# A change to a kernel

A Trainium2 kernel in raw Bass. Each change is traced through the code before it is run; then its result is given, and at the end why.

## The inputs

The reference program's inputs, by name, type and shape:

~~~text
x: float32 [2, 256, 96, 96]
L0_conv_w_a: float32 [9, 256, 3, 3]
L0_conv_w_b: float32 [9, 256, 3, 3]
L0_conv_w_c: float32 [9, 256, 3, 3]
L0_conv_w_d: float32 [9, 256, 3, 3]
L0_conv_w_proj: float32 [256, 1280, 1, 1]
L0_conv_b_proj: float32 [256]
L0_conv_gn_gamma: float32 [256]
L0_conv_gn_beta: float32 [256]
L0_ffn_router_w: float32 [8, 256]
L0_ffn_w1: float32 [8, 256, 256]
L0_ffn_b1: float32 [8, 256]
L0_ffn_w2: float32 [8, 256, 256]
L0_ffn_b2: float32 [8, 256]
~~~

## The kernel

This version passes the check below. Parts that the changes do not touch are left out, as marked.

~~~python
from contextlib import ExitStack
import numpy as np
import concourse.bass as bass
from concourse import mybir
ALU = mybir.AluOpType
ACT = mybir.ActivationFunctionType
AX = mybir.AxisListType
F32 = mybir.dt.float32
F32R = mybir.dt.float32r
F16 = mybir.dt.float16
I32 = mybir.dt.int32
ds = bass.ds
IMAGES, C, H, W = 2, 256, 96, 96
CC = C // 128
PIX = H * W
# ... lines 16 to 19 left out
RT = 48
# ... lines 21 to 24 left out
R = 4
T = R * W
# ... lines 27 to 34 left out
CLASSES = 16
UNITS1 = 16
STEPS = UNITS1 + 3 * CLASSES
# ... lines 38 to 41 left out
E = 8
TC = 384
TT = TC // 128
TP = 2 * TT
CPAIRS = PIX // (2 * TC)
# ... lines 47 to 49 left out
HELD = 3
# ... lines 51 to 55 left out
S = 256
CAP = PIX + S
ETILES = PIX * TOP // S + E
STREAM = IMAGES * ETILES
XC = C + 4
MARK = C
# ... lines 62 to 72 stand in the diff
    return (np.asarray(values)[None, :] == np.arange(n)[:, None]).astype(np.float16)
def pixel_codes():
    y, x = np.divmod(np.arange(PIX), W)
# ... lines 76 to 108 left out
KIN = (112, 120, 108, 128)
# ... lines 110 to 137 left out
def build(nc, a):
    with ExitStack() as ctx:
        def sbuf(on, name, shape, dt=F32):
            return on.enter_context(nc.sbuf_tensor(name, shape, dt))
        def psum(on, name, shape, dt=F32):
            return on.enter_context(nc.psum_tensor(name, shape, dt))
        def sem(name):
            return ctx.enter_context(nc.semaphore(name))
        def sems(names):
            return [sem(n) for n in names.split()]
# ... lines 148 to 150 left out
        xs_dram = nc.dram_tensor("expert_in", [XROWS, XC], F32).ap()
        ys_dram = nc.dram_tensor("expert_out", [TOP * TOKENS + IMAGES * 2 * E * S, C], F32).ap()
        w_dram = nc.dram_tensor("expert_weights", [2, 128, E, 2, CC * C], F32).ap()
# ... lines 154 to 166 left out
        before = sbuf(ctx, "before", [128, 2, 128], F16)
# ... lines 168 to 190 left out
        with ExitStack() as r1:
            r_res = sbuf(r1, "r_res", [128, TP, C])
# ... lines 193 to 195 left out
            r_rstd = sbuf(r1, "r_rstd", [128, 2, TP])
            r_more = sbuf(r1, "r_more", [128, 2, TP])
            r_nmr = sbuf(r1, "r_nmr", [128, 2, TP])
# ... lines 199 to 209 left out
        with ExitStack() as r1:
# ... lines 211 to 217 left out
            with ExitStack() as r2:
                ones = sbuf(r2, "ones", [128, 128])
            rows_st = sbuf(r1, "rows_st", [W, 2, R, 2, C], F16)
            xc_hi = sbuf(r1, "xc_hi", [128, 2, CC, T], F32R)
            xc_lo = sbuf(r1, "xc_lo", [128, 2, CC, T], F32R)
            g_rows = sbuf(r1, "g_rows", [W, 2, R, 3, NB, 3 * TAPS])
            stats = sbuf(r1, "stats", [128, 2, 4, 6])
            mv = sbuf(r1, "mv", [128, 2, 4, 2])
            std = sbuf(r1, "std", [128, 2, 4])
# ... lines 227 to 235 stand in the diff
            bias_parts0 = sbuf(r1, "bias_parts0", [128, 2, ETILES, E])
        r_ln = sbuf(ctx, "r_ln", [128, HELD, TP, XC])
# ... lines 238 to 241 left out
        conv = ExitStack()
        patches = sbuf(conv, "patches", [128, RING, 8 * 2 * C], F16)
        bands = sbuf(conv, "bands", [128, 2, 2, 2 * HALF], F16)
        cat_hi = sbuf(conv, "cat_hi", [128, 2, CC, 2 * HALF], F32R)
        cat_lo = sbuf(conv, "cat_lo", [128, 2, CC, 2 * HALF], F32R)
# ... lines 247 to 252 stand in the diff
        filt_t = sbuf(conv, "filt_t", [KF, PIX], F16)
        sel = sbuf(conv, "sel", [KF, NB, 9, 128], F16)
        conv.close()
        w1_now = sbuf(ctx, "w1_now", [128, 2, 2, CC, C], F32R)
        e_x = sbuf(ctx, "e_x", [128, EX, S // 128, XC])
        w1 = sbuf(ctx, "w1", [128, E, 2, CC * C], F32R)
        sbuf(ctx, "to_y_acc", [128, 416], mybir.dt.uint8)
        e_act = sbuf(ctx, "e_act", [128, 2, CC, S])
# ... lines 261 to 277 left out
        w2 = sbuf(ctx, "w2", [128, E, 2, CC * C], F32R)
# ... lines 279 to 305 left out
        ident_in, bias_in, first_in, consts_in, phase_left, phase_entered = sems(
            "ident_in bias_in first_in consts_in phase_left phase_entered")
        w_loaded, wp_loaded, w_hi_done, w_lo_done, pads_zeroed = sems(
            "w_loaded wp_loaded w_hi_done w_lo_done pads_zeroed")
        x_loaded = sems("x_loaded0 x_loaded1")
        rows_stored = sems("rows_stored0 rows_stored1")
        tok_ready, mv_done, std_done, rstd_done, nmr_done = sems(
            "tok_ready mv_done std_done rstd_done nmr_done")
        xn_done, rows_hi_done, rows_done, ch_ready, xc_hi_done, xc_done = sems(
            "xn_done rows_hi_done rows_done ch_ready xc_hi_done xc_done")
        product_ready, product_kept, taps_centre, taps_near, taps_added = sems(
            "product_ready product_kept taps_centre taps_near taps_added")
        c_consts_in, shift_loaded = sems("c_consts_in shift_loaded")
        f_taken, f_max, f_dve, f_sub, f_exp, f_hi_done, f_split, ft_copied = sems(
            "f_taken f_max f_dve f_sub f_exp f_hi_done f_split ft_copied")
        band_ready, band_hi_done, band_done = sems("band_ready band_hi_done band_done")
        out_ready, cat_hi_done, cat_done, proj_done, y_added = sems(
            "out_ready cat_hi_done cat_done proj_done y_added")
        y_stored = sem("y_stored")
        patch_loaded = sems("patch_loaded0 patch_loaded1 patch_loaded2")
        patch_pooled = sems("patch_pooled0 patch_pooled1 patch_pooled2")
        gn_dve, gn_act, gn_pe = sems("gn_dve gn_act gn_pe")
        r_loaded = sems("r_loaded0 r_loaded1 r_loaded2")
        r_stored = sems("r_stored0 r_stored1")
        r_relu, r_x1, r_tok, r_kept, r_stat, r_moment, r_dev, r_rst, r_factor, r_lnd, r_resd = sems(
            "r_relu r_x1 r_tok r_kept r_stat r_moment r_dev r_rst r_factor r_lnd r_resd")
        r_read, r_picked, r_eith, r_ranked, r_based, r_spread, r_placed = sems(
            "r_read r_picked r_eith r_ranked r_based r_spread r_placed")
        rs_ready, rs_done = sems("rs_ready rs_done")
        r_scattered = sems("r_scattered0 r_scattered1 r_scattered2")
        ws_loaded, ws_hi, ws_lo, ws_stored = sems("ws_loaded ws_hi ws_lo ws_stored")
        y_pooled, filled, tabled, started = sems("y_pooled filled tabled started")
        w_loaded_1, w_loaded_2, b2_loaded = sems("w_loaded_1 w_loaded_2 b2_loaded")
        b1_steps, gate_exp, gate_steps, gate_done = sems("b1_steps gate_exp gate_steps gate_done")
        e_loaded = sems("e_loaded0 e_loaded1 e_loaded2")
        e_turned, e_hi_done, e_lo_done, e_used, w_ready, w_hi_ready, e_first, e_act_done = sems(
            "e_turned e_hi_done e_lo_done e_used w_ready w_hi_ready e_first e_act_done")
        h_hi_done, h_lo_done, e_second, e_out_done = sems("h_hi_done h_lo_done e_second e_out_done")
        e_scattered = sems("e_scattered0 e_scattered1 e_scattered2 e_scattered3")
        o_loaded = sems("o_loaded0 o_loaded1 o_loaded2 o_loaded3")
        res_loaded = sem("res_loaded")
        o_first, o_summed, o_turned, o_copied = sems("o_first o_summed o_turned o_copied")
        o_stored = sems("o_stored0 o_stored1")
# ... lines 349 to 364 left out
        def after(eng, signal, count):
            if count > 0:
                eng.wait_ge(signal, count)
# ... lines 368 to 407 left out
        def kind(s):
            return 0 if s < UNITS1 else 1 + (s - UNITS1) % 3
        def strip(s):
            return s // 2, s % 2
        def grid(s):
            return (s - UNITS1) // 3 // 4, (s - UNITS1) // 3 % 4
        def parts(s):
            return 3 if kind(s) == 3 else 2
        def unit(s):
            if s <= UNITS1:
                return 4 * s
            n, b = divmod(s - UNITS1, 3)
            return 4 * UNITS1 + 14 * n + 4 * b
# ... lines 421 to 432 stand in the diff
            def __init__(self, ticks, relu_from, add_from):
                self.ticks = ticks[:SLOTS]
                turn = lambda first, late: {self.ticks[2 * b + first] + late: b for b in range(BLOCKS) if 2 * b + first >= 0}
                self.relu, self.add = turn(*relu_from), turn(*add_from)
                self.slot = {u: k for k, u in enumerate(self.ticks)}
                self.pair_end = {self.ticks[TP * p + TP - 1]: p for p in range(CPAIRS)}
                self.pair_rank = {self.ticks[TP * p + RANK_AT]: p for p in range(CPAIRS)}
# ... lines 440 to 443 left out
        plans = (Schedule(conv_ticks, (-2, 2), (-1, 1)), Schedule(expert_ticks, (-3, 1), (-3, 3)))
        def ranked_in(k):
            return (k - RANK_AT) // TP if k >= RANK_AT and (k - RANK_AT) % TP == 0 else None
        def slots_before(r, k):
            return r * SLOTS_KEPT + sum(i < ITILES or ranked_in(i) is not None for i in range(k))
        SLOTS_KEPT = sum(i < ITILES or ranked_in(i) is not None for i in range(SLOTS))
# ... lines 450 to 456 stand in the diff
            return 16 * sum(1 if early(k) else 2 for k in range(g % OB, g + 1, OB))
# ... lines 458 to 462 left out
        def halves(s):
            return (384, 192) if kind(s) == 3 else (HALF, HALF)
# ... lines 465 to 497 left out
        def free_first_patches(eng, m):
# ... lines 499 to 503 left out
            eng.wait_ge(pads_zeroed, 16 * 4 * IMAGES)
# ... lines 505 to 529 left out
        def _(sp):
            sp.dma_start(ident[:], a["k_ident"]).then_inc(ident_in, 16)
            for k in range(2):
                sp.dma_start(x_in[:, k], x_dram[0, :, :, k * T:(k + 1) * T]).then_inc(x_loaded[k], 16)
# ... lines 534 to 537 left out
                     (before[:], a["k_before"]), (region[:], a["k_region"]), (token[:], a["k_token"]),
                     (etiles[:], a["k_etiles"]), (b1[:], a["b1"]))
# ... lines 540 to 545 stand in the diff
                    sp.dma_start(dst, rows_st[:, k % 2].rearrange("p r z c -> p r (z c)")).then_inc(rows_stored[k % 2], 16)
                for k in range(GROUPS):
                    if k >= 2:
                        sp.wait_ge(tok_ready, m * GROUPS + k - 1)
                    if m or k >= 2:
                        sp.dma_start(x_in[:, k % 2], x_dram[m, :, :, k * T:(k + 1) * T]).then_inc(x_loaded[k % 2], 16)
                    if k == 2:
                        sp.dma_start(shift[:], a["k_shift"]).then_inc(shift_loaded, 16)
                    if m == 0 and 3 <= k < 3 + len(later):
                        dst, src = later[k - 3]
# ... lines 556 to 561 stand in the diff
                for n in range(loads(0)):
                    if not second_queue(0, n):
# ... lines 564 to 566 left out
                sp.wait_ge(pads_zeroed, 16 * 4 * IMAGES)
                leave(sp)
                enter(sp, m * (2 * N_ENG) + 2 * N_ENG)
                def load_patches(s):
                    if s >= RING:
                        sp.wait_ge(out_ready, m * UNITS + unit(s - RING + 1))
# ... lines 573 to 575 left out
                def store_rows_of(ry, n):
                    o, i = divmod(n, 3)
                    if n % 3 == 0:
                        sp.wait_ge(y_added, 4 * (m * Y_UNITS + UNITS1 + 4 * ry + 4))
# ... lines 580 to 582 left out
                def store_residual(g):
                    sp.wait_ge(r_resd, TT * (g + 1))
                    half = g % 2 * TT
# ... lines 586 to 602 stand in the diff
                        store_residual(kept)
# ... lines 604 to 624 stand in the diff
                kept += 1
            for n in range((STEPS - UNITS1 - 18 + 1) // 2, 18):
                store_rows_of(n // 6, n % 6)
            def fill_ends(r):
                sp.wait_ge(tabled, r * TABLE_ALL + TABLE_ENDS)
                for e in range(E):
                    first = r * XBLOCK + e * CAP
                    end = sp.value_load(region_end[0:1, r, e:e + 1], min_val=first, max_val=first + PIX)
                    sp.dma_start(xs_dram[ds(end, S)], a["k_fill"][r, e]).then_inc(filled, 16)
                sp.wait_ge(filled, 16 * E * (IMAGES + r + 1))
                for u in range(HELD):
                    sp.wait_ge(r_scattered[u], 16 * TP * TOP * (CPAIRS // HELD) * (r + 1))
                sp.wait_ge(tabled, (r + 1) * TABLE_ALL)
            def load_tile(n):
# ... lines 639 to 643 left out
                sp.dma_start(e_x[:, n % EX].rearrange("p j c -> p (j c)"),
                             xs_dram[ds(row, S)].rearrange("(p j) c -> p (j c)", p=128)).then_inc(e_loaded[n % EX], 16)
            def load_outputs(g):
                n = g % OB
                if g == GROUPS_OUT:
                    for u in range(EO):
                        sp.wait_ge(e_scattered[u], 16 * (S // 128) * STREAM // EO)
# ... lines 651 to 656 left out
            sp.wait_ge(out_ready, UNITS + unit(62))
# ... lines 658 to 660 left out
            for n in range(EX, STREAM):
# ... lines 662 to 665 left out
                if n == STREAM - 2 * EARLY:
                    for u in range(2):
                        sp.wait_ge(r_stored[u], 16 * ALL_PAIRS)
# ... lines 669 to 979 left out
        def _(act):
# ... lines 981 to 1010 left out
            def keep_slot(r, k):
                p = r * CPAIRS + k // TP
                if k < ITILES:
# ... lines 1014 to 1016 left out
                    if k % TP == 0 and p >= HELD:
                        act.wait_ge(r_scattered[p % HELD], 16 * TP * TOP * (p // HELD))
# ... lines 1019 to 1033 left out
            def residual(p, i):
                if i == 0:
                    act.wait_ge(r_factor, p + 1)
                if i % TT == 0:
                    after(act, r_stored[i // TT], 16 * p)
                act.activation(r_res[:, i], r_ln[:, p % HELD, i, 0:C], ACT.Identity,
                               bias=r_nmr[:, p % 2, i:i + 1], scale=r_more[:, p % 2, i:i + 1]).then_inc(r_resd, 1)
            def norm_tile(p, i):
                act.activation(r_ln[:, p % HELD, i, 0:C], r_ln[:, p % HELD, i, 0:C], ACT.Identity,
                               bias=r_nmr[:, p % 2, i:i + 1], scale=r_rstd[:, p % 2, i:i + 1]).then_inc(r_lnd, 1)
            def routing(r, u):
                plan = plans[r]
# ... lines 1046 to 1048 left out
                k = plan.slot.get(u - 1)
                if k is not None:
                    keep_slot(r, k)
                b = plan.relu.get(u)
                if b is not None:
                    relu_block(r * BLOCKS + b)
                p = plan.pair_end.get(u - 4)
                if p is not None:
# ... lines 1057 to 1066 stand in the diff
                N = m * GROUPS
                if m:
# ... lines 1069 to 1080 left out
                def keep_products(k, r):
                    after(act, taps_added, N + k - 1)
                    n = unit_at["tap", m, k, r]
                    act.wait_ge(product_ready, n + 1)
                    act.activation(g_rows[:, k % 2, r].rearrange("p i b k -> p (i b k)"),
                                   ps_a[0:W, n % BANKS, 0:GCOL], ACT.Copy).then_inc(product_kept, 1)
# ... lines 1087 to 1092 stand in the diff
                    n = unit_at["own", m, k, o]
                    act.wait_ge(product_ready, n + 1)
                    act.activation(y_acc[:, o, k * T:(k + 1) * T], ps_a[:, n % BANKS, 0:T], ACT.Identity,
# ... lines 1096 to 1099 left out
                def keep_filters(b, h):
                    n = unit_at["turned", m, b, h]
                    act.wait_ge(product_ready, n + 1)
# ... lines 1103 to 1112 stand in the diff
                        deviation(k + 1)
                    if k:
                        keep_own(k - 1, 0)
                        if turned is not None:
# ... lines 1117 to 1156 left out
                def band_hi(s, j):
                    k, first, n = KIN[kind(s)], j * halves(s)[0], halves(s)[j]
                    act.wait_ge(band_ready, 2 * (m * STEPS + s) + j + 1)
                    act.activation(bands[0:k, s % 2, 0, first:first + n], ps_b[0:k, 0:n], ACT.Relu).then_inc(band_hi_done, 1)
                def cat(s, c, j):
                    n = unit(s) + c * parts(s) + j
# ... lines 1163 to 1172 stand in the diff
                        load_block(j)
                    act.wait_ge(gn_dve, 9)
                band_hi(0, 0)
                band_hi(0, 1)
                for s in range(STEPS):
                    if s + 1 < STEPS:
                        band_hi(s + 1, 0)
                    for n in range(CC * parts(s)):
                        cat(s, n // parts(s), n % parts(s))
                        if n == 1 and s + 1 < STEPS:
                            band_hi(s + 1, 1)
                        if m and s == 0 and n == 3:
                            relu_block(0)
                        if m and s == 1 and n == 3:
# ... lines 1187 to 1199 stand in the diff
                act.activation(e_hi[:, n % 2], ps_x[:, n % 2], ACT.Copy).then_inc(e_hi_done, 1)
            def hidden(n):
                u = n % 2
                r, i = divmod(n, ETILES)
# ... lines 1204 to 1208 left out
                act.activation(h_hi[:, u], e_act[:, u], ACT.Copy).then_inc(h_hi_done, 1)
            def weights_hi(n):
# ... lines 1211 to 1214 left out
                act.activation(w1_now[:, u:u + 1, 0].rearrange("p u c f -> p u (c f)"), w1[:, ds(e, 1), 0], ACT.Copy).then_inc(w_hi_ready, 1)
# ... lines 1216 to 1218 left out
            def write_out(g):
# ... lines 1220 to 1224 left out
                act.activation(o_out[:, u], ps_t[:, bank, :, 0:TC], ACT.Copy).then_inc(o_copied, 1)
                act.wait_ge(o_copied, g + 1)
                act.dma_start(out_dram[r, :, :, i * TC:(i + 1) * TC], o_out[:, u]).then_inc(o_stored[u], 16)
            def load_outputs(g):
                n = g % OB
                if g == 0:
                    act.wait_ge(tabled, IMAGES * TABLE_ALL)
                    for u in range(2):
                        act.wait_ge(r_stored[u], 16 * ALL_PAIRS)
                    for u in range(HELD):
                        act.wait_ge(r_scattered[u], 16 * TP * TOP * (ALL_PAIRS // HELD))
                    for u in range(EO):
                        act.wait_ge(e_scattered[u], 16 * (S // 128) * ETILES // EO)
                after(act, o_summed, g - OB + 1)
                act.dma_start(o_y[:, n].rearrange("p k z c -> p k (z c)"),
                              ys_dram[g * 2 * TC:(g + 1) * 2 * TC].rearrange("(k p z) c -> p k (z c)", k=TT, p=128)
                              ).then_inc(o_loaded[n], 16)
                act.dma_start(o_acc[:, n].rearrange("p k c -> p (k c)"), res_dram[g]).then_inc(o_loaded[n], 16)
# ... lines 1243 to 1249 stand in the diff
            act.wait_ge(y_pooled, 16 * 6)
            for j in range(RY):
# ... lines 1252 to 1255 left out
            for n in range(STREAM):
# ... lines 1257 to 1272 left out
                if n + 2 == ETILES:
                    act.wait_ge(tabled, IMAGES * TABLE_ALL)
# ... lines 1275 to 1293 left out
        def _(dve):
# ... lines 1295 to 1300 left out
            def weights_lo(n):
# ... lines 1302 to 1304 left out
                dve.tensor_tensor(flat(w[:, 1]), stage, flat(w[:, 0]).bitcast(F32), ALU.subtract).then_inc(w_lo_done, 1)
# ... lines 1306 to 1352 left out
            def choose(r, i, part):
# ... lines 1354 to 1356 left out
                if part == 0:
                    raw = r_raw[:, p % 2].rearrange("p (t e) -> p t e", e=E)
                    dve.wait_ge(r_factor, p + 1)
                    dve.tensor_tensor(r_pick[:, 0], raw, every(r_rstd[:, p % 2]), ALU.mult).then_inc(r_read, 1)
# ... lines 1361 to 1377 left out
                elif part == 4:
# ... lines 1379 to 1381 left out
                    dve.tensor_tensor(r_either[:, 0:TP], chosen[:, 0], chosen[:, 1], ALU.add).then_inc(r_eith, 1)
# ... lines 1383 to 1388 left out
            def place(r, i, part):
# ... lines 1390 to 1392 left out
                if part == 0:
                    dve.wait_ge(r_kept, slots_before(r, TP * i + RANK_AT + 1))
                    after(dve, started, r)
                    dve.tensor_tensor(r_slot[:], counts[:, 0:TP], next_slot[:].rearrange("p (o e) -> p o e", o=1)
                                      .broadcast_to([128, TP, E]), ALU.add).then_inc(r_spread, 1)
                    dve.wait_ge(r_spread, 3 * p + 1)
                    dve.tensor_tensor(next_slot[:], next_slot[:], counts[:, TP], ALU.add).then_inc(r_based, 1)
                elif part == 1:
                    dve.tensor_copy(marks[:, :, MARK], r_mark[:, p % 2])
                    dve.tensor_copy(marks[:, :, MARK + 1], token[:, p * TP:(p + 1) * TP])
                    dve.tensor_tensor(r_slot_of[:].rearrange("p a t e -> p a (t e)"),
                                      r_chosen[:, p % 2].rearrange("p a t e -> p a (t e)"),
                                      r_slot[:].rearrange("p (a t) e -> p a (t e)", a=1).broadcast_to([128, TOP, TP * E]),
                                      ALU.mult).then_inc(r_spread, 1)
                else:
                    dve.wait_ge(r_spread, 3 * p + 2)
                    dve.tensor_reduce(r_pos_f[:].rearrange("p a t -> p (a t)"),
# ... lines 1410 to 1415 stand in the diff
                done[0] += 1
                dve.wait_ge(tabled, done[0])
            def tables(r, part):
# ... lines 1419 to 1421 left out
                if part == 0:
                    dve.wait_ge(r_based, (r + 1) * CPAIRS)
                    if r == 0:
                        dve.wait_ge(r_scattered[0], 16 * TP * TOP * (CPAIRS // HELD))
# ... lines 1426 to 1460 left out
            def first_biases(r):
                one, each = (bias_parts0[:, 0], tables1.ge[:])[r], (bias_parts0[:, 1], bias_parts1[:])[r]
                if r == 0:
                    dve.wait_ge(r_scattered[1], 16 * TP * TOP * (CPAIRS // HELD))
# ... lines 1465 to 1470 left out
            def routing(r, u):
                plan = plans[r]
# ... lines 1473 to 1475 left out
                k = plan.slot.get(u - 2)
                if k is not None and k < ITILES:
                    moments(r, k)
                p = plan.pair_end.get(u - 5)
                if p is not None:
                    deviations(r * CPAIRS + p)
                for part in range(6):
# ... lines 1483 to 1488 stand in the diff
                        place(r, p, part)
                for part in range(5):
                    if plan.pair_rank.get(u - 4 - 2 * part) == CPAIRS - 1:
                        tables(r, part)
            for m in range(IMAGES):
# ... lines 1494 to 1510 left out
                def factors(k):
# ... lines 1512 to 1514 left out
                    dve.scalar_tensor_tensor(out=nmr[0:W, k % 2], in0=mv[0:W, k % 2, :, 0], scalar=-1.0, in1=rstd[0:W, k % 2],
                                             op0=ALU.mult, op1=ALU.mult).then_inc(nmr_done, 1)
                nine = lambda z: z.rearrange("p (g k) -> p g k", k=TAPS)
                rows = lambda z: z.rearrange("p (r b k) -> p r b k", r=R2, b=NB)
                def lower(b):
# ... lines 1520 to 1522 left out
                    dve.tensor_tensor(rows(f_low[:, u]), rows(ps_a[0:W, n % BANKS, 0:R2 * FCOL]), taps[:, row:row + R2, :, 1, :],
                                      ALU.add).then_inc(f_taken, 1)
# ... lines 1525 to 1527 left out
                    dve.tensor_tensor(nine(f_low[:, u]), nine(f_low[:, u]), fred[:, 2 * u].unsqueeze(2).broadcast_to([W, R2 * NB, TAPS]),
                                      ALU.subtract).then_inc(f_sub, 1)
                def weights(b):
# ... lines 1531 to 1533 left out
                    dve.tensor_reduce(fred[:, 1], nine(f_low[:, b % 2]), AX.X, ALU.add).then_inc(f_dve, 1)
# ... lines 1535 to 1537 left out
                    dve.scalar_tensor_tensor(out=nine(f_low[:, b % 2]), in0=nine(f_low[:, b % 2]), scalar=SCALE,
                                             in1=fred[:, 3].unsqueeze(2).broadcast_to([W, R2 * NB, TAPS]),
                                             op0=ALU.mult, op1=ALU.mult).then_inc(f_dve, 1)
                    dve.wait_ge(f_dve, base + 3)
                    if b:
                        dve.wait_ge(product_ready, unit_at["turned", m, b - 1, 1] + 1)
                    filters = f_low[:, b % 2].rearrange("p (r f) -> p r f", r=R2)
# ... lines 1545 to 1550 stand in the diff
                        statistics(k + 1)
                    dve.wait_ge(xc_hi_done, N + k + 1)
                    dve.tensor_tensor(xc_lo[:, u], ps_ch[:, :, 0:T], xc_hi[:, u].bitcast(F32),
                                      ALU.subtract).then_inc(xc_done, 1)
# ... lines 1555 to 1557 left out
                    after(dve, rows_stored[u], 16 * (m * (GROUPS // 2) + k // 2))
                    dve.tensor_scalar(rows_st[:, u, :, 0], xn[:, u], SCALE, None, ALU.mult).then_inc(rows_hi_done, 1)
                    if summed_in(k) is not None:
                        lower(summed_in(k))
                    if weighed_in(k) is not None:
                        weights(weighed_in(k))
# ... lines 1564 to 1569 stand in the diff
                    weights_lo(0)
                    weights_lo(1)
# ... lines 1572 to 1582 left out
                def band_lo(s, j):
                    k, first, n = KIN[kind(s)], j * halves(s)[0], halves(s)[j]
                    dve.wait_ge(band_hi_done, 2 * (m * STEPS + s) + j + 1)
                    dve.scalar_tensor_tensor(out=bands[0:k, s % 2, 1, first:first + n], in0=ps_b[0:k, 0:n], scalar=0.0,
                                             in1=bands[0:k, s % 2, 0, first:first + n],
                                             op0=ALU.max, op1=ALU.subtract).then_inc(band_done, 1)
                def split(s, c, j):
                    n = unit(s) + c * parts(s) + j
                    dve.wait_ge(cat_hi_done, m * UNITS + n + 1)
                    dve.scalar_tensor_tensor(out=cat_pixels(cat_lo[:, s % 2, c], s, j), in0=out_pixels(ps_o[:, n % 2], s),
                                             scalar=UNSCALE, in1=cat_pixels(cat_hi[:, s % 2, c].bitcast(F32), s, j),
                                             op0=ALU.mult, op1=ALU.subtract).then_inc(cat_done, 1)
                def add(s, o, half):
                    if s == UNITS1 + 2 and o == 0 and half == 0:
                        dve.wait_ge(y_added, 4 * (m * Y_UNITS + UNITS1))
                    dve.wait_ge(proj_done, 4 * (m * STEPS + s) + 2 * o + half + 1)
                    here = grid_pixels(y_acc[:, o], s, half)
                    dve.tensor_tensor(here, chunk_pixels(ps_y[:, o, half, 0:HALF], s), here, ALU.add).then_inc(y_added, 1)
                def seen(ry, n):
                    o, i = n // 6, n % 6
                    if n == 0:
                        dve.wait_ge(y_added, 4 * (m * Y_UNITS + UNITS1 + 4 * ry + 4))
# ... lines 1605 to 1607 left out
                def adds(s, o):
# ... lines 1609 to 1618 stand in the diff
                band_lo(0, 0)
                band_lo(0, 1)
                for s in range(STEPS):
                    if s + 1 < STEPS:
                        band_lo(s + 1, 0)
                    for n in range(CC * parts(s)):
                        split(s, n // parts(s), n % parts(s))
                        if n == 1 and s + 1 < STEPS:
                            band_lo(s + 1, 1)
                        if m and s == 1 and n == 0:
                            add_block(0)
                        if m:
# ... lines 1631 to 1639 stand in the diff
                            seen(ry, 2 * late + n)
                for o in range(CC):
                    adds(STEPS - 1, o)
# ... lines 1643 to 1646 left out
            dve.memset(r_ln[:, 0, :, MARK:XC], 0.0)
            dve.drain()
            def input_lo(n):
# ... lines 1650 to 1652 left out
                dve.tensor_tensor(e_lo[:, u], ps_x[:, u], e_hi[:, u].bitcast(F32), ALU.subtract).then_inc(e_lo_done, 1)
                if r:
                    dve.wait_ge(e_scattered[n % EO], 16 * (S // 128) * ((n - ETILES) // EO + 1))
                dve.scalar_tensor_tensor(out=e_dest[:, i], in0=e_x[:, x, :, MARK], scalar=erank[r][:, i:i + 1],
                                         in1=e_x[:, x, :, MARK + 1], op0=ALU.is_gt, op1=ALU.add).then_inc(e_used, 1)
            def weights(n):
# ... lines 1659 to 1662 left out
                dve.tensor_copy(w1_now[:, u:u + 1, 1].rearrange("p u c f -> p u (c f)"), w1[:, ds(e, 1), 1]).then_inc(w_ready, 1)
            def hidden_lo(n):
                u = n % 2
                dve.wait_ge(h_hi_done, n + 1)
                dve.tensor_tensor(h_lo[:, u], e_act[:, u], h_hi[:, u].bitcast(F32), ALU.subtract).then_inc(h_lo_done, 1)
            def output(n):
# ... lines 1669 to 1675 left out
                dve.tensor_tensor(e_out[:, n % EO], ps_2[:, u], b2[:, ds(e, 1)].broadcast_to([128, S // 128, C]),
                                  ALU.add).then_inc(e_out_done, 1)
# ... lines 1678 to 1682 left out
            def gates(r):
# ... lines 1684 to 1693 left out
                dve.tensor_tensor(gate[:, 1, here], soft1[:, 5], soft1[:, 2], ALU.mult).then_inc(gate_done, 1)
            def weigh_first(g):
# ... lines 1696 to 1701 left out
                for k in range(TT):
                    t = g * TT + k
                    rest = res_early[:, g - GROUPS_OUT, k] if early(g) else o_acc[:, n, k]
                    dve.scalar_tensor_tensor(out=o_acc[:, n, k], in0=o_y[:, n, k, 0], scalar=gate[:, 0, t:t + 1],
                                             in1=rest, op0=ALU.mult, op1=ALU.add).then_inc(o_first, 1)
            def weigh_second(g):
                n = g % OB
                after(dve, o_turned, g - 1)
                for k in range(TT):
                    t = g * TT + k
                    dve.wait_ge(o_first, t + 1)
# ... lines 1713 to 1719 stand in the diff
            input_lo(1)
            first_biases(0)
            dve.memset(r_ln[:, 1, :, MARK:XC], 0.0)
# ... lines 1723 to 1753 left out
        def _(pool):
# ... lines 1755 to 1761 left out
            def scatter_rows(p, q):
                if q == 0:
                    pool.wait_ge(r_placed, p + 1)
                    pool.wait_ge(r_lnd, TP * (p + 1))
                for k in range(4 * q, 4 * q + 4):
                    t, z = divmod(k, TOP)
                    pool.indirect_dma_start(out=xs_dram, out_offset=bass.IndirectOffsetOnAxis(ap=r_pos[:, p % HELD, z, t:t + 1], axis=0),
                                            in_=r_ln[:, p % HELD, t], in_offset=None).then_inc(r_scattered[p % HELD], 16)
            for m in range(IMAGES):
# ... lines 1771 to 1775 left out
                for k in range(GROUPS):
                    n, u = m * GROUPS + k, k % 2
                    def add(i, b, nb):
                        row, end = k * R + PAD - (i - 1) * (DILS[b] if i != 1 else 0), 0
                        while end < R:
                            at_row, first = (row + end) % RT, end
# ... lines 1782 to 1879 left out
~~~

## The check

Each version is built for the chip and then run in the instruction-level simulator with its race detector on. The run must end, and the outputs must be finite and agree with the reference within bounds. A version can fail by a data race, a semaphore race, a deadlock, NaN or inf, wrong values, a read of memory that it has not written, or a refusal by the build. The simulator fills memory that was never written with NaN and refuses most reads of bytes that still belong to an earlier tile.

## Change 1, to the kernel above

~~~diff
--- before.py
+++ after.py
@@ -62,11 +62,13 @@
 XBLOCK = E * CAP + E * S
 XROWS = IMAGES * XBLOCK
 EARLY = 5
+EARLY_W = 3
 BIG = 1e30
 OB = 4
 EX = 3
 EO = 4
 GROUPS_OUT = PIX // TC
+WS_LEN = 8 * CC * C
 def at(start, n, step=1):
     return slice(start, start + (n - 1) * step + 1, step)
 def one_hot(values, n):
@@ -227,9 +229,6 @@
             rstd = sbuf(r1, "rstd", [128, 2, 4])
             nmr = sbuf(r1, "nmr", [128, 2, 4])
         with ExitStack() as r1:
-            ws_in = sbuf(r1, "ws_in", [128, 2, 2, CC * C])
-            ws_out = sbuf(r1, "ws_out", [128, 2, 2, 2, CC * C], F32R)
-        with ExitStack() as r1:
             tables0 = Tables(r1, "tables0")
         with ExitStack() as r1:
             sbuf(r1, "first_held", [128, TP, XC])
@@ -247,6 +246,11 @@
         with ExitStack() as r1:
             wg_stage = sbuf(r1, "wg_stage", [128, CC * GCOL])
             wp_stage = sbuf(r1, "wp_stage", [128, 5 * CC * C])
+        with ExitStack() as r1:
+            sbuf(r1, "first_own", [128, PIX - WS_LEN], F32)
+            ws_in = sbuf(r1, "ws_in", [128, 4, WS_LEN // 4])
+            sbuf(r1, "second_own", [128, PIX - WS_LEN], F32)
+            ws_out = sbuf(r1, "ws_out", [128, 2, 2, 2, CC * C], F32R)
         y_acc = sbuf(conv, "y_acc", [128, CC, PIX])
         ident16 = sbuf(conv, "ident16", [W, W], F16)
         wp = sbuf(conv, "wp", [128, 2, 4 * CC, C], F32R)
@@ -421,12 +425,7 @@
         UNITS = unit(STEPS)
         RANK_AT = TP + 4
         SLOTS = RANK_AT + TP * (CPAIRS - 1) + 1
-        conv_ticks = list(range(unit(2) + 1, unit(UNITS1), 3))
-        for s_ in range(UNITS1, STEPS):
-            first = 2 if kind(s_) == 1 and s_ > UNITS1 else 1
-            conv_ticks += [unit(s_) + first]
-            if kind(s_) == 3:
-                conv_ticks += [unit(s_) + 5]
+        conv_ticks = [unit(2) + 1 + 13 * k_ // 4 for k_ in range(SLOTS)]
         step_of_tick = [s_ for s_ in range(STEPS) for n_ in range(CC * parts(s_))]
         expert_ticks = [4 * 3 + (7 * k_ + 1) // 2 for k_ in range(SLOTS)]
         class Schedule:
@@ -450,7 +449,7 @@
         ALL_PAIRS, ALL_BLOCKS = IMAGES * CPAIRS, IMAGES * BLOCKS
         TABLE_ENDS, TABLE_ALL = 1, 21
         def split_step(i):
-            return 4 + 6 * i
+            return 3 + i + i // 3
         def early(g):
             return GROUPS_OUT <= g < GROUPS_OUT + EARLY
         def out_loads(g):
@@ -540,6 +539,10 @@
             leave(sp)
             for m in range(IMAGES):
                 enter(sp, m * (2 * N_ENG) + N_ENG)
+                def fill_rest(i):
+                    r, e = divmod(i, E)
+                    first = r * XBLOCK + E * CAP + e * S
+                    sp.dma_start(xs_dram[first:first + S], a["k_fill"][r, E + e]).then_inc(filled, 16)
                 def store_rows(k):
                     sp.wait_ge(rows_done, m * GROUPS + k + 1)
                     dst = rows_dram[m, XPAD + k * R:XPAD + (k + 1) * R, 1:1 + W].rearrange("r x c -> x r c")
@@ -556,6 +559,8 @@
                         sp.dma_start(dst, src).then_inc(consts_in, 16)
                     if k >= 4:
                         store_rows(k - 4)
+                    if m and 4 <= k < 4 + IMAGES * E:
+                        fill_rest(k - 4)
                 for k in range(GROUPS - 4, GROUPS):
                     store_rows(k)
                 free_first_patches(sp, m)
@@ -586,17 +591,6 @@
                     sp.dma_start(res_dram[g], r_res[:, half:half + TT].rearrange("p k c -> p (k c)")).then_inc(r_stored[g % 2], 16)
                 def residual_step(g):
                     return step_of_tick[plans[0].kept(g // 2, g % 2)]
-                def load_weights(i):
-                    after(sp, ws_lo, i - 1)
-                    sp.dma_start(ws_in[:, i % 2], a[("w1", "w2")[i // 4]].rearrange("p (e c) -> p e c", e=E)[:, i % 4 * 2:i % 4 * 2 + 2]
-                                 ).then_inc(ws_loaded, 16)
-                def store_weights(i):
-                    sp.wait_ge(ws_lo, i + 1)
-                    sp.dma_start(w_dram[i // 4, :, i % 4 * 2:i % 4 * 2 + 2], ws_out[:, i % 2].bitcast(F32)).then_inc(ws_stored, 16)
-                def fill_rest(i):
-                    r, e = divmod(i, E)
-                    first = r * XBLOCK + E * CAP + e * S
-                    sp.dma_start(xs_dram[first:first + S], a["k_fill"][r, E + e]).then_inc(filled, 16)
                 kept = 0
                 for s in range(STEPS):
                     while m and kept < 2 * CPAIRS and residual_step(kept) + 3 <= s:
@@ -604,21 +598,12 @@
                         kept += 1
                     if s:
                         load_patches(s)
-                    if not m:
-                        for i in range(8):
-                            if s == split_step(i) - 3:
-                                load_weights(i)
-                            if s == split_step(i) + 2:
-                                store_weights(i)
-                        if 20 <= s < 20 + 2 * IMAGES * E and s % 2 == 0:
-                            fill_rest((s - 20) // 2)
                     behind = s - UNITS1 - 18
                     if behind >= 0 and behind % 2 == 0:
                         store_rows_of(behind // 12, behind % 12 // 2)
                 if not m:
                     for n in range((STEPS - UNITS1 - 18 + 1) // 2, 24):
                         store_rows_of(n // 6, n % 6)
-                    sp.wait_ge(ws_stored, 16 * 8)
                     leave(sp)
             while kept < 2 * CPAIRS:
                 store_residual(kept)
@@ -1057,10 +1042,10 @@
                     deviate(r * CPAIRS + p)
                 for i in range(TP):
                     p = plan.pair_end.get(u - 6 - 2 * i)
-                    if p is not None:
+                    if p is not None and not r:
                         residual(r * CPAIRS + p, i)
                     p = plan.pair_end.get(u - 7 - 2 * i)
-                    if p is not None:
+                    if p is not None and not r:
                         norm_tile(r * CPAIRS + p, i)
             for m in range(IMAGES):
                 enter(act, m * (2 * N_ENG) + N_ENG)
@@ -1087,6 +1072,8 @@
                 def keep_own(k, o):
                     if m and k == 0 and o == 0:
                         act.wait_ge(y_stored, 16 * 24 * m)
+                    if m == 0 and k == (PIX - WS_LEN) // T and o == 0:
+                        act.wait_ge(ws_stored, 16 * 8)
                     if m == 0 and k == 0 and o == 0:
                         act.wait_ge(bias_in, 16)
                         act.wait_ge(w_lo_done, 3)
@@ -1103,10 +1090,30 @@
                     col = b * (R2 * W) + h * (R2 * W // 2)
                     act.activation(filt_t[0:2 * FCOL, col:col + R2 * W // 2], ps_ft[0:2 * FCOL, n % BANKS, 0:R2 * W // 2],
                                    ACT.Copy).then_inc(product_kept, 1)
+                def load_weights(i):
+                    after(act, ws_lo, i - 3)
+                    act.dma_start(ws_in[:, i % 4].rearrange("p (e c) -> p e c", e=2),
+                                  a[("w1", "w2")[i // 4]].rearrange("p (e c) -> p e c", e=E)[:, i % 4 * 2:i % 4 * 2 + 2]
+                                  ).then_inc(ws_loaded, 16)
+                def weights_split(i):
+                    act.wait_ge(ws_loaded, 16 * (i + 1))
+                    after(act, ws_stored, 16 * (i - 1))
+                    act.activation(ws_out[:, i % 2, :, 0], ws_in[:, i % 4].rearrange("p (e c) -> p e c", e=2), ACT.Copy).then_inc(ws_hi, 1)
+                def store_weights(i):
+                    act.wait_ge(ws_lo, i + 1)
+                    act.dma_start(w_dram[i // 4, :, i % 4 * 2:i % 4 * 2 + 2], ws_out[:, i % 2].bitcast(F32)).then_inc(ws_stored, 16)
                 def step(k):
                     turned = turned_in(k)
                     act.wait_ge(ch_ready, N + k + 1)
                     act.activation(xc_hi[:, k % 2], ps_ch[:, :, 0:T], ACT.Copy).then_inc(xc_hi_done, 1)
+                    for i in range(8):
+                        if not m and k == split_step(i) + 1:
+                            store_weights(i)
+                        if not m and k == split_step(i) - 2:
+                            load_weights(i)
+                    for i in range(8):
+                        if not m and k == split_step(i):
+                            weights_split(i)
                     if k:
                         keep_products(k - 1, 2)
                     if k + 1 < GROUPS:
@@ -1163,10 +1170,6 @@
                     act.wait_ge(out_ready, m * UNITS + n + 1)
                     act.activation(cat_pixels(cat_hi[:, s % 2, c], s, j), out_pixels(ps_o[:, n % 2], s), ACT.Copy,
                                    scale=UNSCALE).then_inc(cat_hi_done, 1)
-                def weights_split(i):
-                    act.wait_ge(ws_loaded, 16 * (i + 1))
-                    after(act, ws_stored, 16 * (i - 1))
-                    act.activation(ws_out[:, i % 2, :, 0], ws_in[:, i % 2], ACT.Copy).then_inc(ws_hi, 1)
                 if m:
                     act.wait_ge(y_stored, 16 * 24)
                     for j in range(RY):
@@ -1187,13 +1190,13 @@
                             load_block(RY)
                         if m:
                             routing(0, unit(s) + n)
-                    for i in range(8):
-                        if not m and s == split_step(i):
-                            weights_split(i)
                 if not m:
                     leave(act)
+            act.dma_start(w1[:, 0:EARLY_W].rearrange("p e z c -> p (e z c)").bitcast(F32),
+                          w_dram[0, :, 0:EARLY_W].rearrange("p e z c -> p (e z c)")).then_inc(w_loaded_1, 16)
             act.wait_ge(proj_done, 4 * IMAGES * STEPS)
-            act.dma_start(w1[:].rearrange("p e z c -> p (e z c)").bitcast(F32), w_dram[0].rearrange("p e z c -> p (e z c)")).then_inc(w_loaded_1, 16)
+            act.dma_start(w1[:, EARLY_W:E].rearrange("p e z c -> p (e z c)").bitcast(F32),
+                          w_dram[0, :, EARLY_W:E].rearrange("p e z c -> p (e z c)")).then_inc(w_loaded_1, 16)
             act.dma_start(w2[:].rearrange("p e z c -> p (e z c)").bitcast(F32), w_dram[1].rearrange("p e z c -> p (e z c)")).then_inc(w_loaded_2, 16)
             def input_hi(n):
                 act.wait_ge(e_turned, n + 1)
@@ -1243,7 +1246,7 @@
             act.wait_ge(tabled, TABLE_ALL)
             input_hi(0)
             input_hi(1)
-            act.wait_ge(w_loaded_1, 16)
+            act.wait_ge(w_loaded_1, 32)
             weights_hi(0)
             weights_hi(1)
             act.wait_ge(y_stored, 16 * (24 + 18))
@@ -1410,6 +1413,16 @@
                                       r_slot_of[:].rearrange("p a t e -> p (a t) e"), AX.X, ALU.add).then_inc(r_spread, 1)
                     dve.wait_ge(r_spread, 3 * p + 3)
                     dve.tensor_copy(r_pos[:, p % HELD], r_pos_f[:]).then_inc(r_placed, 1)
+            def residual(p, i):
+                if i == 0:
+                    dve.wait_ge(r_factor, p + 1)
+                if i % TT == 0:
+                    dve.wait_ge(r_stored[i // TT], 16 * p)
+                dve.tensor_scalar(r_res[:, i], r_ln[:, p % HELD, i, 0:C], r_more[:, p % 2, i:i + 1], r_nmr[:, p % 2, i:i + 1],
+                                  ALU.mult, ALU.add).then_inc(r_resd, 1)
+            def norm_tile(p, i):
+                dve.tensor_scalar(r_ln[:, p % HELD, i, 0:C], r_ln[:, p % HELD, i, 0:C], r_rstd[:, p % 2, i:i + 1],
+                                  r_nmr[:, p % 2, i:i + 1], ALU.mult, ALU.add).then_inc(r_lnd, 1)
             done = [0]
             def table_step(ins):
                 ins.then_inc(tabled, 1)
@@ -1483,6 +1496,13 @@
                     p = plan.pair_end.get(u - 6 - part // 2)
                     if p is not None:
                         choose(r, p, part)
+                for i in range(TP):
+                    p = plan.pair_end.get(u - 6 - 2 * i)
+                    if p is not None and r:
+                        residual(r * CPAIRS + p, i)
+                    p = plan.pair_end.get(u - 7 - 2 * i)
+                    if p is not None and r:
+                        norm_tile(r * CPAIRS + p, i)
                 for part in range(3):
                     p = plan.pair_rank.get(u - 2 - part)
                     if p is not None:
@@ -1545,6 +1565,10 @@
                     dve.tensor_copy(f16[:, :, 0], filters).then_inc(f_hi_done, 1)
                     dve.wait_ge(f_hi_done, done + 1)
                     dve.tensor_tensor(f16[:, :, 1], filters, f16[:, :, 0], ALU.subtract).then_inc(f_split, 1)
+                def weights_rest(i):
+                    dve.wait_ge(ws_hi, i + 1)
+                    dve.tensor_tensor(ws_out[:, i % 2, :, 1], ws_in[:, i % 4].rearrange("p (e c) -> p e c", e=2),
+                                      ws_out[:, i % 2, :, 0].bitcast(F32), ALU.subtract).then_inc(ws_lo, 1)
                 def step(k):
                     u = k % 2
                     if k + 1 < GROUPS:
@@ -1564,6 +1588,9 @@
                     dve.wait_ge(rows_hi_done, N + k + 1)
                     dve.scalar_tensor_tensor(out=rows_st[:, u, :, 1], in0=xn[:, u], scalar=SCALE, in1=rows_st[:, u, :, 0],
                                              op0=ALU.mult, op1=ALU.subtract).then_inc(rows_done, 1)
+                    for i in range(8):
+                        if not m and k == split_step(i):
+                            weights_rest(i)
                 statistics(0)
                 factors(0)
                 if m == 0:
@@ -1609,10 +1636,6 @@
                     if s >= 0 and last_branch(s):
                         for half in range(2):
                             add(s, o, half)
-                def weights_rest(i):
-                    dve.wait_ge(ws_hi, i + 1)
-                    dve.tensor_tensor(ws_out[:, i % 2, :, 1], ws_in[:, i % 2], ws_out[:, i % 2, :, 0].bitcast(F32),
-                                      ALU.subtract).then_inc(ws_lo, 1)
                 if m:
                     dve.memset(r_ln[:, :, :, MARK:XC], 0.0)
                     dve.memset(r_either[:], 0.0)
@@ -1631,9 +1654,6 @@
                             routing(0, unit(s) + n)
                         if n in (1, 3):
                             adds(s - 1, n // 2)
-                    for i in range(8):
-                        if not m and s == split_step(i):
-                            weights_rest(i)
                     ry, late = divmod(s - UNITS1 - 13, 12)
                     if s >= UNITS1 + 13 and late < 6:
                         for n in range(2):
@@ -1713,7 +1733,7 @@
                     last = dve.scalar_tensor_tensor(out=o_sum[:, g % 2, k], in0=o_y[:, n, k, 1], scalar=gate[:, 1, t:t + 1],
                                                     in1=o_acc[:, n, k], op0=ALU.mult, op1=ALU.add)
                 last.then_inc(o_summed, 1)
-            dve.wait_ge(w_loaded_1, 16)
+            dve.wait_ge(w_loaded_1, 32)
             weights(0)
             weights(1)
             input_lo(0)
~~~

### Trace

1. Hunks in diff order.
   - New constants EARLY_W = 3 and WS_LEN = 8*2*256 = 4096.
   - ws_in and ws_out leave their own r1 region for a stack under y_acc; ws_in has four slots.
   - conv_ticks becomes a formula; split_step becomes 3+i+i//3.
   - fill_rest (SP, `filled`) moves to the m=1 group loop.
   - SP loses load_weights, store_weights and `wait_ge(ws_stored, 16 * 8)`.
   - ACT residual and norm_tile run only for r=0; DVE runs them for r=1 (r_res, r_ln, r_resd, r_lnd).
   - keep_own gains a ws_stored wait.
   - ACT group steps gain load, split and store; DVE group steps gain weights_rest.
   - The w1 load becomes two DMAs, the first before proj_done; both w_loaded_1 waits become 32.

2. Placement. PIX-WS_LEN = 5120 floats. The new stack is 5120+4096+5120+4096 = 18432 floats (ws_out is 2*2*2*512 = 4096), exactly y_acc's 2*9216. So ws_in is y_acc[:,0,5120:9216] and ws_out is y_acc[:,1,5120:9216]. Nothing grows past y_acc. Could wg_stage and wp_stage lie under ws_in? GCOL fits one bank (`ps_a[0:W, n % BANKS, 0:GCOL]`), so they take at most 1024+2560 = 3584 floats, inside first_own.

3. Does keep_own overwrite the staging early? T=384. k=12 ends at float 4992. k=13 covers 4992..5375 and is the first overlap. 5120//384 = 13, so `act.wait_ge(ws_stored, 16 * 8)` stands at k=13, o=0, before o=1 too. All eight stores landed implies all splits, subtractions and loads are over. No early overwrite.

4. Does that wait hang? split_step is 3,4,5,7,8,9,11,12. Loads fall at 1,2,3,5,6,7,9,10 and stores at 4,5,6,8,9,10,12,13. keep_own(13,0) runs in step 14, after the store of step 13. The store in ACT step k+1 waits ws_lo from the end of DVE step k. That needs ws_hi from the start of ACT step k, and f_exp-type work from ACT's earlier steps. No edge points forward.

5. Slot reuse. load 4 (step 6) waits ws_lo >= 1, so tile 0 is subtracted; load 7 waits >= 4. weights_rest follows ws_hi, so both readers are done. Splitting tile 2 waits ws_stored >= 16 before rewriting ws_out slot 0; tile 7 waits 96. Shapes: ws_in[:, i%4] is 1024 viewed as [2,512], matching ws_out[:, i%2, :, 0].

6. Can different increments meet `wait_ge(ws_loaded, 16 * (i + 1))`? By step 3 loads 0, 1 and 2 are issued with no wait between them, all on ACT. The Trainium skill's DMA page says completion is not FIFO per issuing engine, and that DMAs sharing a semaphore can fill a count early. On silicon this is a true exposure. What the check does is tested next.

7. In the version that passes, the removed SP loads were serial: store i waited ws_lo i+1 before load i+1. Its ws_stored was not. Splitting tile i waited 16*(i-1), while store i-1 needed only ws_lo >= i, reached with store i-2 still unconfirmed. So two same-queue stores of equal shape could feed one intermediate wait, and that was accepted. The new loads are the same form: one queue, 128 partitions, equal sizes. This remains the main risk, though the printed evidence points to the detector accepting it.

8. Early w1 load. After the conv base, w1_now takes 8192 B and e_x 3*2*260*4 = 6240 B, so w1 starts at 14432. Three experts of 4096 B end at 26720. With RING taken as 3 from the three patch_loaded semaphores, patches end at 24576. Sixteen strips over 9216 pixels give HALF = 288, so bands end at 29184, where cat_hi begins. The load overlies patches and bands only. ACT issues it after its last cat, which waited for every out_ready, so the matmuls that read patches and bands are past, as are the loads and splits that fed them. proj_done still guards experts 3..7, which reach cat. A fourth expert would end at 30816, over cat_hi, so 3 is the fitting bound.

9. w_dram read after write: ACT itself passed ws_stored >= 128 in step 14, closing the removed SP wait. Both w_loaded_1 waits ask 32, the sum of both DMAs.

10. DVE residual for p=12..23. Operands are SBUF fp32 with two [P,1] fp32 scalars and mult then add, equal to Identity(scale, bias). r_factor >= p+1 guards r_more and r_nmr. r_stored[i//TT] >= 16p guards r_res: at p=12 both halves of pair 11 are stored. norm_tile(i) comes one tick after residual(i) on the same engine.

11. Do two engines mix r_lnd increments? DVE's r=1 work reaches pair_end only after moments on slots that ACT kept, and ACT kept those after its r=0 norm_tiles on a strict FIFO. Thus 72 ACT increments precede the DVE ones. ACT's next rewrite of r_ln waits r_scattered, which followed r_lnd. For r_rstd[p%2], the writer for p+2 follows DVE moments of p+2, later than norm_tile(p,5) at +17 ticks, since a pair takes 21 ticks. SP's r=1 store positions are left out, so their interlock with DVE cannot be traced in full.

12. conv_ticks: SLOTS = 10+66+1 = 77. Ticks are 9,12,15,18,22,...; the last is 9+13*76//4 = 256. UNITS is 64+14*16 = 288. The last norm is at 239+17 = 256 and the last tables part at 256+12 = 268, both inside. Relu for b=1 is at 11 and add at 13, before slot 2 at 15. PE lines are left out.

13. fill_rest: k=4..19 gives all 16 fills, in m=1 only. fill_ends still waits 16*8*(2+r+1) = 384 then 512, and SP issues the fills earlier. The rows lie past E*CAP, apart from the scattered rows.

14. Weighing. No overlap, missing count or cycle is met. The riskiest new access is ACT's early w1 load over patches and bands, closed by the final out_ready wait in cat. The shared ws_loaded count and the hidden SP and PE lines keep doubt alive. The forecast is that the check is passed.

Verdict before the run: it passes the check (chance of passing: 71 in 100).

### Result

The version failed with a semaphore race.

~~~text
SemaphoreRace: Activation (I-33542) waits for semaphore $187 ws_loaded >= 16, which can be met by Activation (I-33490) (incremented it to 16) and also by Activation (I-33540) (incremented it to 48): on hardware the wait may pass after either.
~~~

## Trying a fix

Step 6 found it: `ws_loaded >= 16` is `weights_split(0)`; I-33490, to 16, is load 0; I-33540, to 48, is load 2 in step 3. Each slot needs its own semaphore. Likewise split 2's `ws_stored` wait follows stores 0 and 1, so stores get one per slot.

~~~diff
--- before.py
+++ after.py
@@ -338,5 +338,7 @@
         rs_ready, rs_done = sems("rs_ready rs_done")
         r_scattered = sems("r_scattered0 r_scattered1 r_scattered2")
-        ws_loaded, ws_hi, ws_lo, ws_stored = sems("ws_loaded ws_hi ws_lo ws_stored")
+        ws_loaded = sems("ws_loaded0 ws_loaded1 ws_loaded2 ws_loaded3")
+        ws_stored = sems("ws_stored0 ws_stored1")
+        ws_hi, ws_lo = sems("ws_hi ws_lo")
         y_pooled, filled, tabled, started = sems("y_pooled filled tabled started")
         w_loaded_1, w_loaded_2, b2_loaded = sems("w_loaded_1 w_loaded_2 b2_loaded")
@@ -1074,5 +1076,6 @@
                         act.wait_ge(y_stored, 16 * 24 * m)
                     if m == 0 and k == (PIX - WS_LEN) // T and o == 0:
-                        act.wait_ge(ws_stored, 16 * 8)
+                        for v in range(2):
+                            act.wait_ge(ws_stored[v], 16 * 4)
                     if m == 0 and k == 0 and o == 0:
                         act.wait_ge(bias_in, 16)
@@ -1095,12 +1098,12 @@
                     act.dma_start(ws_in[:, i % 4].rearrange("p (e c) -> p e c", e=2),
                                   a[("w1", "w2")[i // 4]].rearrange("p (e c) -> p e c", e=E)[:, i % 4 * 2:i % 4 * 2 + 2]
-                                  ).then_inc(ws_loaded, 16)
+                                  ).then_inc(ws_loaded[i % 4], 16)
                 def weights_split(i):
-                    act.wait_ge(ws_loaded, 16 * (i + 1))
-                    after(act, ws_stored, 16 * (i - 1))
+                    act.wait_ge(ws_loaded[i % 4], 16 * (i // 4 + 1))
+                    after(act, ws_stored[i % 2], 16 * (i // 2))
                     act.activation(ws_out[:, i % 2, :, 0], ws_in[:, i % 4].rearrange("p (e c) -> p e c", e=2), ACT.Copy).then_inc(ws_hi, 1)
                 def store_weights(i):
                     act.wait_ge(ws_lo, i + 1)
-                    act.dma_start(w_dram[i // 4, :, i % 4 * 2:i % 4 * 2 + 2], ws_out[:, i % 2].bitcast(F32)).then_inc(ws_stored, 16)
+                    act.dma_start(w_dram[i // 4, :, i % 4 * 2:i % 4 * 2 + 2], ws_out[:, i % 2].bitcast(F32)).then_inc(ws_stored[i % 2], 16)
                 def step(k):
                     turned = turned_in(k)
~~~

Load i+4 waits for a subtraction that follows split i, and store i follows split i, so no increment beyond a wait's count can precede that wait. The counts are 16 and 32 for loads, up to 48 in splits and 64 in `keep_own` for stores. Four more semaphores are needed, likely within the 256 on the core, of which some are reserved. A second race in the moved normalisation or the early `w1` load may have been hidden by the first. Chance of passing: 66 in 100.

The patched version passed the check.

The run confirms that one semaphore per slot removes the reported race, and that the semaphores fit, which the forecast could only guess because of the left-out lines. The patch cures the fault and gives up no overlap: each split still waits for the load of its own tile and for the store two before it. The `ws_stored` hunks were not run alone, so no run shows whether the check needed them. The patched version was not run on a chip.

## Why change 1 failed

The deciding rule is in the Trainium skill's DMA page: completion is not FIFO per issuing engine, and DMAs in flight that share a semaphore can fill a count early. Before the change, SP's `store_weights(i)` waited `ws_lo` >= `i + 1` ahead of `load_weights(i + 1)`, so each load came after the wait for the one before.

A chip is exposed: sixteen +1s from engines serving different loads can add up to 16 before tile 0 has landed.

The trace in hindsight. Step 6 found the exact wait and the exact rule. Step 7 then let it go: "The new loads are the same form". The comparison was with the old stores, and it does not hold: before each old store SP waited for `ws_lo`, which needs a load issued after the previous store, while no `ws_lo` wait stands between loads 0, 1 and 2. The acceptance of a different semaphore, `ws_stored`, was taken to license the loads. Step 14's forecast of a pass rests on this inference.

Step 5 also closed too early. "Splitting tile 2 waits ws_stored >= 16" does not prove that store 0 has landed, since ACT issues store 1 earlier in the same group step, k = 5. The message did not report this second exposure, and the patched version removes it. Step 9's full-count waits, 128 and 32, are sound because they need every increment.

To carry over. When a change lets several DMAs that increment one semaphore be in flight, list for each wait those that are not ordered after it, whichever engine issues them. Treat a wait for less than their full total as a race, unless the uncounted increments are ordered after the counted ones. Acceptance of another semaphore in the old kernel is no evidence for it.
